# A change to a kernel

A Trainium2 kernel in Tile for eight cores. Each change is traced through the code before it is run; then its result is given, and at the end why.

## The inputs

From the reference program:

~~~python
kernel_name = 'mk_prb_d1_jaxref_r4_f2f730'
~~~

The reference program's inputs, by name, type and shape, before any split over the cores:

~~~text
L0_attn_x: bfloat16 [16, 512, 256]
L0_attn_Wq: bfloat16 [256, 256]
L0_attn_Wk: bfloat16 [256, 256]
L0_attn_Wv: bfloat16 [256, 256]
L0_attn_Wo: bfloat16 [256, 256]
L0_ffn_router_w: bfloat16 [32, 256]
L0_ffn_router_bias: bfloat16 [32]
L0_ffn_gate_w: bfloat16 [32, 128, 256]
L0_ffn_up_w: bfloat16 [32, 128, 256]
L0_ffn_down_w: bfloat16 [32, 256, 128]
L0_ffn_sgate_w: bfloat16 [512, 256]
L0_ffn_sup_w: bfloat16 [512, 256]
L0_ffn_sdown_w: bfloat16 [256, 512]
~~~

## The kernel

This version passes the check below.

~~~python
import math
from contextlib import ExitStack
from concourse import mybir, bass
from concourse.libnrt import ArmIdentity, get_dma_mask_from_physical
BF = mybir.dt.bfloat16
F32 = mybir.dt.float32
I32 = mybir.dt.int32
U32 = mybir.dt.uint32
U16 = mybir.dt.uint16
F16 = mybir.dt.float16
A = mybir.ActivationFunctionType
OP = mybir.AluOpType
AX = mybir.AxisListType
GRP = [list(range(8))]
def input_shard_spec():
    return {"L0_attn_x": (("core_a", "core_b", "hbm"), None, None)}
def kernel(tc, ins, outs):
    nc = tc.nc
    out = outs[0]
    x_d = ins["L0_attn_x"][:, :, :].rearrange("b t d -> (b t) d")
    w_d = {k: ins["L0_" + k] for k in ("attn_Wq", "attn_Wk", "attn_Wv", "attn_Wo", "ffn_router_w", "ffn_router_bias",
                                       "ffn_gate_w", "ffn_up_w", "ffn_down_w", "ffn_sgate_w", "ffn_sup_w", "ffn_sdown_w")}
    with tc.sbuf_pool(name="c", bufs=1) as cp, tc.sbuf_pool(name="w", bufs=2) as wp:
        xt = cp.tile([128, 8, 256], BF, name="xt")
        for b in range(2):
            nc.sync.dma_start(out=xt[:, 4 * b:4 * b + 4, :], in_=x_d[512 * b:512 * b + 512, :].rearrange("(j p) d -> p j d", p=128))
        def load_n(eng, name, src, c, tag=None):
            t = (wp.tile([128, c, src.shape[1]], BF, name=name, tag=tag, bufs=12) if tag else
                 cp.tile([128, c, src.shape[1]], BF, name=name))
            eng.dma_start(out=t[:], in_=src.rearrange("(c p) d -> p c d", p=128))
            return t
        rw = cp.tile([32, 256], BF, name="rw")
        nc.sync.dma_start(out=rw[:], in_=w_d["ffn_router_w"][:, :])
        rb = cp.tile([128, 32], BF, name="rb")
        nc.sync.dma_start(out=rb[:], in_=w_d["ffn_router_bias"][:].partition_broadcast(128))
        wkN = load_n(nc.scalar, "wkN", w_d["attn_Wk"][:, :], 2)
        wqN = load_n(nc.scalar, "wqN", w_d["attn_Wq"][:, :], 2)
        wvN = load_n(nc.scalar, "wvN", w_d["attn_Wv"][:, :], 2)
        dum = cp.tile([128, 1], F32, name="dum")
        nc.vector.memset(dum[:], 0.0)
        nc.scalar.activation(dum[:], dum[:], A.Sin)
        xT = cp.tile([128, 2, 1024], BF, name="xT")
        for c in range(2):
            nc.sync.dma_start_transpose(out=xT[:, c, :], in_=x_d[:, c * 128:(c + 1) * 128])
        gT = cp.tile([128, 2, 4096], BF, name="gT")
        uT = cp.tile([128, 2, 4096], BF, name="uT")
        dT = cp.tile([128, 1, 8192], BF, name="dT")
        g_d = w_d["ffn_gate_w"][:, :, :].rearrange("e h d -> (e h) d")
        u_d = w_d["ffn_up_w"][:, :, :].rearrange("e h d -> (e h) d")
        d_d = w_d["ffn_down_w"][:, :, :].rearrange("e d h -> (e d) h")
        for o in range(4):
            for (t, src) in ((gT, g_d), (uT, u_d)):
                for c in range(2):
                    nc.sync.dma_start_transpose(out=t[:, c, 1024 * o:1024 * o + 1024], in_=src[1024 * o:1024 * o + 1024, c * 128:(c + 1) * 128])
            for c in range(2):
                r = 2048 * o + 1024 * c
                nc.sync.dma_start_transpose(out=dT[:, 0, r:r + 1024], in_=d_d[r:r + 1024, :])
        sgN = load_n(nc.sync, "sgN", w_d["ffn_sgate_w"][:, :], 4, "xg")
        suN = load_n(nc.sync, "suN", w_d["ffn_sup_w"][:, :], 4, "xg")
        sdN = load_n(nc.sync, "sdN", w_d["ffn_sdown_w"][:, :], 2, "xg")
        woN = load_n(nc.sync, "woN", w_d["attn_Wo"][:, :], 2)
        z = cp.tile([128, 128], BF, name="z")
        nc.vector.memset(z[:], 0.0)
        ident = cp.tile([128, 128], BF, name="ident")
        nc.gpsimd.affine_select(out=ident[:], in_=z[:], pattern=[[-1, 128]], compare_op=OP.not_equal, fill=1.0,
                                base=0, channel_multiplier=1)
        pi = cp.tile([128, 2], I32, name="pi")
        nc.gpsimd.iota(pi[:, 0:1], pattern=[[0, 1]], base=0, channel_multiplier=1)
        ti = wp.tile([128, 512], I32, name="ti", tag="y")
        nc.gpsimd.iota(ti[:], pattern=[[1, 512]], base=0, channel_multiplier=0)
        ones = cp.tile([128, 128], BF, name="ones")
        nc.vector.memset(ones[:], 1.0)
        cmask = cp.tile([128, 128], BF, name="cmask")
        nc.gpsimd.affine_select(out=cmask[:], in_=ones[:], pattern=[[1, 128]], compare_op=OP.is_ge, fill=0.0,
                                base=0, channel_multiplier=-1)
        onh = cp.tile([128, 128], F16, name="onh")
        nc.vector.memset(onh[:], 1.0)
        tri = cp.tile([128, 128], F16, name="tri")
        nc.gpsimd.affine_select(out=tri[:], in_=onh[:], pattern=[[1, 128]], compare_op=OP.is_gt, fill=0.0,
                                base=0, channel_multiplier=-1)
        pm = cp.tile([128, 2], I32, name="pm")
        nc.vector.tensor_scalar(out=pm[:, 0:1], in0=pi[:, 0:1], scalar1=7, scalar2=None, op0=OP.bitwise_and)
        nc.vector.tensor_scalar(out=pm[:, 1:2], in0=pi[:, 0:1], scalar1=16, scalar2=None, op0=OP.bitwise_and)
        pf = cp.tile([128, 4], F32, name="pf")
        nc.vector.tensor_scalar(out=pf[:, 0:1], in0=pm[:, 0:1], scalar1=-0.125, scalar2=None, op0=OP.mult)
        nc.vector.tensor_scalar(out=pf[:, 1:2], in0=pm[:, 1:2], scalar1=-0.25 / 16, scalar2=0.25,
                                op0=OP.mult, op1=OP.add)
        nc.vector.memset(pf[:, 2:3], 10000.0)
        ve = cp.tile([128, 8], F32, name="ve")
        mh = cp.tile([128, 4], F32, name="mh")
        nc.vector.memset(mh[:], -0.5)
        nc.gpsimd.tensor_tensor(out=pf[:, 3:4], in0=pf[:, 2:3], in1=pf[:, 0:1], op=OP.pow)
        nc.vector.tensor_scalar(out=pf[:, 3:4], in0=pf[:, 3:4], scalar1=1.0 / (2 * math.pi), scalar2=None, op0=OP.mult)
        ang = wp.tile([128, 512], F32, name="ang", tag="y")
        nc.vector.tensor_scalar(out=ang[:], in0=ti[:], scalar1=pf[:, 3:4], scalar2=pf[:, 1:2], op0=OP.mult, op1=OP.add)
        cs = cp.tile([128, 512], F32, name="cs")
        nc.vector.tensor_scalar(out=cs[:], in0=ang[:], scalar1=12582912.0, scalar2=None, op0=OP.add)
        const_last = nc.vector.scalar_tensor_tensor(out=ang[:], in0=cs[:], scalar=12582912.0, in1=ang[:], op0=OP.subtract, op1=OP.subtract)
        id2i = cp.tile([128, 16], I32, name="id2i")
        nc.gpsimd.iota(id2i[:], pattern=[[256, 4], [0, 4]], base=0, channel_multiplier=2)
        id2 = cp.tile([128, 16], F16, name="id2")
        nc.vector.tensor_copy(out=id2[:], in_=id2i[:])
        iorep = cp.tile([128, 128, 16], F16, name="iorep")
        m16a = cp.tile([128, 8], F16, name="m16a")
        m16 = cp.tile([128, 8], F16, name="m16")
        s16 = cp.tile([128, 8, 16], F16, name="s16")
        s16r = cp.tile([128, 16], F32, name="s16r")
        fold = cp.tile([128, 4, 2, 16], BF, name="fold")
        i4 = ident[:].rearrange("p (a b c) -> p a b c", a=4, b=2)
        foldm = fold[:].rearrange("p a b c -> p (a b c)")
        wqE = cp.tile([128, 2, 512], BF, name="wqE")
        wkE = cp.tile([128, 2, 512], BF, name="wkE")
        wvT = cp.tile([128, 2, 256], BF, name="wvT")
        woT = cp.tile([128, 2, 256], BF, name="woT")
        sgT = cp.tile([128, 2, 512], BF, name="sgT")
        suT = cp.tile([128, 2, 512], BF, name="suT")
        sdT = cp.tile([128, 4, 256], BF, name="sdT")
        rwT = cp.tile([128, 2, 32], BF, name="rwT")
        xn = cp.tile([128, 8, 256], BF, name="xn")
        xnT = cp.tile([128, 2, 512, 2], BF, name="xnT")
        vaug = cp.tile([128, 8, 16, 17], BF, name="vaug")
        res = xn
        acc = cp.tile([128, 8, 256], F32, name="acc")
        st = cp.tile([128, 8, 6], F32, name="st")
        mv = cp.tile([128, 8, 2], F32, name="mv")
        rstd = cp.tile([128, 8], F32, name="rstd")
        nmr = cp.tile([128, 8], F32, name="nmr")
        idx = cp.tile([128, 2, 32, 8], U16, name="idx")
        swr = cp.tile([128, 32], F32, name="swr")
        rbf = cp.tile([128, 32], F32, name="rbf")
        sli = cp.tile([128, 8, 4], I32, name="sli")
        dg = cp.tile([128, 8, 128, 4], BF, name="dg")
        RL = cp.tile([128, 2, 4, 4, 4], F32, name="RL")
        with tc.psum_pool(name="pS", bufs=2) as pS, tc.psum_pool(name="pY", bufs=1) as pY, tc.psum_pool(name="pO", bufs=1) as pO, \
                tc.tile_pool(name="dr", bufs=1, space=bass.MemoryType.DRAM) as dr, ExitStack() as stk:
            gu_cm = ExitStack()
            pM = gu_cm.enter_context(tc.psum_pool(name="pM", bufs=2))
            yd = [dr.tile([4096, 256], BF, name="yd%d" % b) for b in range(2)]
            dve_last = [None]
            rts = {}
            s4s = {}
            pool_last = [None]
            def layernorm(b):
                js = slice(4 * b, 4 * b + 4)
                for j in range(4 * b, 4 * b + 4):
                    nc.vector.bn_stats(out=st[:, j, :], in_=xt[:, j, :])
                    nc.vector.bn_aggr(out=mv[:, j, :], in_=st[:, j, :])
                nc.vector.tensor_scalar(out=ve[:, js], in0=mv[:, js, 1], scalar1=1e-5, scalar2=None, op0=OP.add)
                pool_last[0] = nc.gpsimd.tensor_tensor(out=rstd[:, js], in0=ve[:, js], in1=mh[:, 0:4], op=OP.pow)
                nc.vector.scalar_tensor_tensor(out=nmr[:, js], in0=mv[:, js, 0], scalar=-1.0, in1=rstd[:, js], op0=OP.mult, op1=OP.mult)
            def PP(b):
                return pY
            def TG(b):
                return "y"
            def normalize(b):
                for j in range(4 * b, 4 * b + 4):
                    (nc.gpsimd if b else nc.vector).tensor_scalar(out=xn[:, j, :], in0=xt[:, j, :], scalar1=rstd[:, j:j + 1], scalar2=nmr[:, j:j + 1],
                                            op0=OP.mult, op1=OP.add)
                for kt in range(2):
                    pt = (pY if b else pS).tile([128, 4, 128], BF, name="pt", tag="y" if b else "s")
                    for j in range(4):
                        nc.tensor.transpose(pt[:, j, :], xn[:, 4 * b + j, kt * 128:(kt + 1) * 128], ident[:])
                    if True:
                        nc.scalar.activation(xnT[:, b, :, kt], pt[:].rearrange("p j t -> p (j t)"), A.Copy)
            def load_router():
                pt = pY.tile([128, 2, 32], BF, name="ptr", tag="y")
                for kt in range(2):
                    nc.tensor.transpose(pt[:, kt, :], rw[:, kt * 128:(kt + 1) * 128], ident[0:32, 0:32])
                nc.vector.tensor_copy(out=rwT[:], in_=pt[:])
                ps = pY.tile([128, 32], F32, name="psr", tag="y")
                for kt in range(2):
                    nc.tensor.matmul(ps[:], lhsT=ones[:], rhs=rwT[:, kt, :], start=kt == 0, stop=kt == 1)
                nc.vector.tensor_copy(out=swr[:], in_=ps[:])
                nc.vector.tensor_copy(out=rbf[:], in_=rb[:])
            def wtrans(src, nr, nk, pool, tag):
                pt = pool.tile([128, nk, nr * 128], BF, name="ptw", tag=tag)
                for k in range(nk):
                    for r in range(nr):
                        nc.tensor.transpose(pt[:, k, r * 128:r * 128 + 128], src[:, r, k * 128:k * 128 + 128], ident[:])
                return pt
            def ext(src, dst):
                pt = wtrans(src, 2, 2, pS, "s")
                v = pt[:].rearrange("p k (h i) -> p (k h) i", h=16)
                d = dst[:].rearrange("p k (h i) -> p (k h) i", h=16)
                nc.scalar.activation(d[:, :, 0:16], v[:, :, :], A.Copy)
                nc.scalar.activation(d[:, :, 16:24], v[:, :, 8:16], A.Copy, scale=-1.0)
                nc.scalar.activation(d[:, :, 24:32], v[:, :, 0:8], A.Copy)
            def wcopy(src, dst, nr, nk, pool, tag):
                pt = wtrans(src, nr, nk, pool, tag)
                nc.scalar.activation(dst[:], pt[:], A.Copy)
            def route(b, mid=None):
                js = slice(4 * b, 4 * b + 4)
                def bj(t):
                    return t.unsqueeze(1).to_broadcast([128, 4, 32])
                def be(t):
                    return t.unsqueeze(2).to_broadcast([128, 4, 32])
                pr = PP(b).tile([128, 4, 32], F32, name="pr", tag=TG(b))
                for j in range(4):
                    for kt in range(2):
                        nc.tensor.matmul(pr[:, j, :], lhsT=xT[:, kt, (4 * b + j) * 128:(4 * b + j + 1) * 128], rhs=rwT[:, kt, :],
                                         start=kt == 0, stop=kt == 1)
                t1 = wp.tile([128, 4, 32], F32, name="t1")
                lg = wp.tile([128, 4, 32], F32, name="lg")
                nc.vector.tensor_tensor(out=t1[:], in0=bj(swr[:]), in1=be(nmr[:, js]), op=OP.mult)
                nc.vector.tensor_tensor(out=t1[:], in0=t1[:], in1=bj(rbf[:]), op=OP.add)
                nc.vector.tensor_tensor(out=lg[:], in0=pr[:], in1=be(rstd[:, js]), op=OP.mult)
                nc.vector.tensor_tensor(out=lg[:], in0=lg[:], in1=t1[:], op=OP.add)
                mx = wp.tile([128, 4], F32, name="mx")
                nc.vector.tensor_reduce(out=mx[:], in_=lg[:], axis=AX.X, op=OP.max)
                lgl = nc.vector.tensor_tensor(out=lg[:], in0=lg[:], in1=be(mx[:]), op=OP.subtract)
                ex = wp.tile([128, 4, 32], F32, name="ex")
                nc.scalar.activation(ex[:], lg[:], A.Exp)
                if mid is not None:
                    with tc.issue_after(lgl.ins):
                        mid()
                v8 = wp.tile([128, 4, 8], F32, name="v8")
                i8x = wp.tile([128, 4, 8], U32, name="i8x")
                for j in range(4):
                    nc.vector.max(out=v8[:, j, :], in_=ex[:, j, :])
                for j in range(4):
                    nc.vector.max_index(out=i8x[:, j, :], in_max=v8[:, j, :], in_values=ex[:, j, :])
                ek = wp.tile([128, 4, 4], F16, name="ek")
                nc.vector.tensor_copy(out=ek[:], in_=i8x[:, :, 0:4])
                ohe = wp.tile([128, 32, 16], F16, name="ohe")
                nc.vector.tensor_tensor(out=ohe[:], in0=iorep[:, 0:32, :],
                                        in1=ek[:].rearrange("p j k -> p (j k)").unsqueeze(1).to_broadcast([128, 32, 16]), op=OP.is_equal)
                mk2 = wp.tile([128, 32, 4, 2], F16, name="mk2")
                o4 = ohe[:].rearrange("p e (j k) -> p e j k", j=4)
                nc.vector.tensor_tensor(out=mk2[:], in0=o4[:, :, :, 0:2], in1=o4[:, :, :, 2:4], op=OP.add)
                msk = wp.tile([128, 32, 4], F16, name="msk")
                nc.vector.tensor_tensor(out=msk[:], in0=mk2[:, :, :, 0], in1=mk2[:, :, :, 1], op=OP.add)
                prk = PP(b).tile([128, 4, 32], F32, name="prk", tag=TG(b))
                for jj in range(4):
                    for j2 in range(jj + 1):
                        nc.tensor.matmul(prk[:, jj, :], lhsT=tri[:] if j2 == jj else onh[:], rhs=msk[:, :, j2],
                                         start=j2 == 0, stop=j2 == jj)
                ohid = wp.tile([128, 32, 16], F16, name="ohid")
                nc.vector.tensor_tensor(out=ohid[:], in0=ohe[:], in1=id2[:].unsqueeze(1).to_broadcast([128, 32, 16]), op=OP.mult)
                rk1 = wp.tile([128, 32, 4, 4], F16, name="rk1")
                nc.vector.tensor_tensor(out=rk1[:], in0=ohe[:].rearrange("p e (j k) -> p e j k", j=4),
                                        in1=prk[:].rearrange("p j e -> p e j").unsqueeze(3).to_broadcast([128, 32, 4, 4]), op=OP.mult)
                rk = wp.tile([128, 16], F32, name="rk")
                nc.vector.tensor_reduce(out=rk[:], in_=rk1[:].rearrange("p e j k -> p (j k) e"), axis=AX.X, op=OP.add)
                rkh = wp.tile([128, 16], F16, name="rkh")
                nc.vector.tensor_copy(out=rkh[:], in_=rk[:])
                ohc = wp.tile([128, 128, 16], F16, name="ohc", tag="hs")
                nc.vector.tensor_tensor(out=ohc[:], in0=iorep[:], in1=rkh[:].unsqueeze(1).to_broadcast([128, 128, 16]), op=OP.is_equal)
                plt = PP(b).tile([128, 32], F32, name="plt", tag=TG(b))
                for jk in range(16):
                    nc.tensor.matmul(plt[:], lhsT=ohc[:, :, jk], rhs=ohid[:, :, jk], start=jk == 0, stop=jk == 15)
                lm = wp.tile([128, 8, 32], F16, name="lm")
                nc.vector.tensor_tensor(out=lm[:], in0=plt[:].unsqueeze(1).to_broadcast([128, 8, 32]),
                                        in1=m16[:].unsqueeze(2).to_broadcast([128, 8, 32]), op=OP.mult)
                pix = PP(b).tile([128, 8, 32], F32, name="pix", tag=TG(b))
                nc.tensor.matmul(pix[:].rearrange("p a e -> p (a e)"), lhsT=s16[:].rearrange("p a c -> p (a c)"),
                                 rhs=lm[:].rearrange("p a e -> p (a e)"), start=True, stop=True)
                dve_last[0] = nc.vector.tensor_copy(out=idx[:, b].rearrange("p e a -> p a e"), in_=pix[:])
                sl = wp.tile([128, 16], F32, name="sl")
                nc.vector.scalar_tensor_tensor(out=sl[:], in0=ek[:].rearrange("p j k -> p (j k)"), scalar=128.0, in1=rk[:], op0=OP.mult, op1=OP.add)
                nc.vector.tensor_scalar(out=sli[:, js, :], in0=sl[:].rearrange("p (j k) -> p j k", j=4), scalar1=4095.0, scalar2=None, op0=OP.min)
                rts[b] = (ex, v8, msk, rk)
                return ex, v8, ek, rk
            def route_tail(b, ex, v8, ek, rk):
                js = slice(4 * b, 4 * b + 4)
                zz = wp.tile([128, 4], F32, name="zz")
                nc.vector.tensor_reduce(out=zz[:], in_=ex[:], axis=AX.X, op=OP.add)
                s4 = wp.tile([128, 4], F32, name="s4")
                nc.vector.tensor_reduce(out=s4[:], in_=v8[:, :, 0:4], axis=AX.X, op=OP.add)
                nc.vector.scalar_tensor_tensor(out=s4[:], in0=zz[:], scalar=1e-12, in1=s4[:], op0=OP.mult, op1=OP.max)
                nc.vector.reciprocal(out=s4[:], in_=s4[:])
                s4s[b] = s4
                wk = wp.tile([128, 4, 4], BF, name="wk")
                nc.vector.tensor_tensor(out=wk[:], in0=v8[:, :, 0:4], in1=s4[:].unsqueeze(2).to_broadcast([128, 4, 4]), op=OP.mult)
                for j in range(4):
                    nc.vector.tensor_tensor(out=dg[:, 4 * b + j], in0=idrep[:], in1=wk[:, j, :].unsqueeze(1).to_broadcast([128, 128, 4]), op=OP.mult)
            def vproj(b):
                pv = pS.tile([128, 4, 256], F32, name="pv", tag="s")
                for j in range(4):
                    for kt in range(2):
                        nc.tensor.matmul(pv[:, j, :], lhsT=xnT[:, b, j * 128:j * 128 + 128, kt],
                                         rhs=wvT[:, kt, :], start=kt == 0, stop=kt == 1)
                nc.scalar.activation(vaug[:, 4 * b:4 * b + 4, :, 0:16], pv[:].rearrange("p j (h i) -> p j h i", h=16), A.Copy)
            act_last = [None]
            cnt = [0]
            def swiglu(o, p, n):
                th = wp.tile([128, 256], BF, name="th", bufs=3)
                act_last[0] = nc.scalar.activation(th[:, 0:n], p[:, 0, 0:n], A.Silu)
                nc.vector.tensor_tensor(out=o, in0=th[:, 0:n], in1=p[:, 1, 0:n], op=OP.mult)
            def moe_group(b, q):
                xg = wp.tile([128, 512, 2], BF, name="xg", bufs=12)
                nc.gpsimd.indirect_copy(xg[:], xnT[:, b], idx[:, b, 4 * q:4 * q + 4, :].rearrange("p e a -> p (e a)"),
                                        i_know_this_is_slow=True)
                y = wp.tile([128, 4, 256], BF, name="y")
                py = pS.tile([128, 4, 256], F32, name="py", tag="s")
                for e2 in range(2):
                    p = pM.tile([128, 2, 256], F32, name="gu", tag="gu")
                    for (s, w) in ((0, gT), (1, uT)):
                        for ee in range(2):
                            e4 = 2 * e2 + ee
                            e = 4 * q + e4
                            for kt in range(2):
                                nc.tensor.matmul(p[:, s, ee * 128:ee * 128 + 128], lhsT=w[:, kt, e * 128:e * 128 + 128],
                                                 rhs=xg[:, e4 * 128:e4 * 128 + 128, kt], start=kt == 0, stop=kt == 1)
                    hh = wp.tile([128, 256], BF, name="hh", bufs=3)
                    swiglu(hh[:], p, 256)
                    for ee in range(2):
                        e = 4 * q + 2 * e2 + ee
                        nc.tensor.matmul(py[:, 2 * e2 + ee, :], lhsT=hh[:, ee * 128:ee * 128 + 128], rhs=dT[:, 0, e * 256:e * 256 + 256],
                                         start=True, stop=True)
                    if e2 == 0:
                        nc.scalar.activation(y[:, 0:2, :], py[:, 0:2, :], A.Copy)
                    else:
                        nc.vector.tensor_copy(out=y[:, 2:4, :], in_=py[:, 2:4, :])
                nc.sync.dma_start(out=yd[b][512 * q:512 * q + 512, :].rearrange("(e c) d -> c e d", e=4), in_=y[:])
            qs, ks = {}, {}
            def qk(b, g, src=None):
                gs = slice(g * 128, (g + 1) * 128) if isinstance(g, int) else bass.ds(g * 128, 128)
                if b == 0 and src is None:
                    pk = pM.tile([128, 512], F32, name="pk", tag="gu")[:]
                    pq = pM.tile([128, 512], F32, name="pq", tag="gu")[:]
                else:
                    p = pS.tile([128, 2, 512], F32, name="pqk", tag="s")
                    pk, pq = p[:, 0, :], p[:, 1, :]
                for (p, w) in ((pk, wkE), (pq, wqE)):
                    for kt in range(2):
                        nc.tensor.matmul(p, lhsT=w[:, kt, gs], rhs=xnT[:, b, :, kt] if src is None else src[:, :, kt], start=kt == 0, stop=kt == 1)
                kc = wp.tile([128, 512], BF, name="kc")
                qs[b, str(g)] = wp.tile([128, 512], BF, name="qs", tag="qs" if src is None else "xg", bufs=4 if src is None else 12)
                ks[b, str(g)] = wp.tile([128, 512], BF, name="ks", tag="ks" if src is None else "xg", bufs=4 if src is None else 12)
                nc.vector.tensor_tensor(out=kc[:], in0=pk, in1=cs[:], op=OP.mult)
                nc.vector.tensor_tensor(out=qs[b, str(g)][:], in0=pq, in1=cs[:], op=OP.mult)
                p2 = pO.tile([128, 512], F32, name="pk2", tag="o")
                nc.tensor.matmul(p2[:], lhsT=foldm, rhs=kc[:], start=True, stop=True)
                nc.scalar.activation(ks[b, str(g)][:], p2[:], A.Copy)
                return qs[b, str(g)], ks[b, str(g)]
            def attn_group(b, g):
                k_, q_ = ks[b, str(g)], qs[b, str(g)]
                E = wp.tile([128, 4, 1280], BF, name="E")
                eo = [0, 512, 1024, 896]
                def score(dst, h, j):
                    nc.tensor.matmul(dst, lhsT=k_[32 * h:32 * h + 32, 128 * j:128 * j + 128],
                                     rhs=q_[32 * h:32 * h + 32, 128 * j:512], start=True, stop=True)
                for js, n in (((0,), 512), ((1, 3), 512), ((2,), 256)):
                    for hp in range(2):
                        cnt[0] += 1
                        if b and cnt[0] % 3 == 2:
                            ps = p3.tile([128, 2, 512], F32, name="ps", tag="s3")
                        else:
                            ps = pS.tile([128, 2, 512], F32, name="ps", tag="s")
                        o = 0
                        for j in js:
                            for h2 in range(2):
                                score(ps[:, h2, o:o + 512 - 128 * j], 2 * hp + h2, j)
                            o += 512 - 128 * j
                        act_last[0] = nc.scalar.activation(E[:, 2 * hp:2 * hp + 2, eo[js[0]]:eo[js[0]] + n], ps[:, :, 0:n], A.Exp, scale=0.25)
                for j in range(4):
                    nc.vector.tensor_tensor(out=E[:, :, eo[j]:eo[j] + 128], in0=E[:, :, eo[j]:eo[j] + 128],
                                            in1=cmask[:].unsqueeze(1).to_broadcast([128, 4, 128]), op=OP.mult)
                po = pO.tile([128, 4, 4, 17], F32, name="po", tag="o")
                for i in range(4):
                    for h in range(4):
                        for j in range(i + 1):
                            c0 = eo[j] + 128 * (i - j)
                            nc.tensor.matmul(po[:, i, h, :], lhsT=E[:, h, c0:c0 + 128],
                                             rhs=vaug[:, 4 * b + j, 4 * g + h, :], start=j == 0, stop=j == i)
                rl = RL[:, b, g]
                nc.vector.reciprocal(out=rl, in_=po[:, :, :, 16])
                nc.vector.tensor_tensor(out=osb[:, b, :, 4 * g:4 * g + 4, :], in0=po[:, :, :, 0:16],
                                        in1=rl.unsqueeze(3).to_broadcast([128, 4, 4, 16]), op=OP.mult)
            def shared(b):
                hs = wp.tile([128, 4, 512], BF, name="hs")
                for c in range(4):
                    for h in range(2):
                        p = pM.tile([128, 2, 256], F32, name="gu", tag="gu")
                        for (s, w) in ((0, sgT), (1, suT)):
                            for kt in range(2):
                                nc.tensor.matmul(p[:, s, :], lhsT=w[:, kt, c * 128:c * 128 + 128],
                                                 rhs=xnT[:, b, h * 256:h * 256 + 256, kt], start=kt == 0, stop=kt == 1)
                        swiglu(hs[:, c, h * 256:h * 256 + 256], p, 256)
                return hs
            def base(b, hs, yks=None, tiles=range(4)):
                for i in tiles:
                    pc = pY.tile([128, 256], F32, name="pc", tag="y")
                    ts = slice(i * 128, i * 128 + 128)
                    mm = [(hs[:, c, ts], sdT[:, c, :]) for c in range(4)]
                    if yks is not None:
                        mm += [(dg[:, 4 * b + i, :, k], yks[i][:, k, :]) for k in range(4)]
                    for n, (l, r) in enumerate(mm):
                        nc.tensor.matmul(pc[:], lhsT=l, rhs=r, start=n == 0, stop=n == len(mm) - 1)
                    nc.vector.tensor_tensor(out=acc[:, 4 * b + i, :], in0=pc[:], in1=xt[:, 4 * b + i, :], op=OP.add)
            def final(b):
                oT = wp.tile([128, 2, 512], BF, name="oT", bufs=1)
                for kt in range(2):
                    pt = pO.tile([128, 4, 128], BF, name="pt", tag="o")
                    for i in range(4):
                        nc.tensor.transpose(pt[:, i, :], osb[:, b, i, 8 * kt:8 * kt + 8, :], ident[:])
                    nc.vector.tensor_copy(out=oT[:, kt, :], in_=pt[:].rearrange("p j t -> p (j t)"))
                for i in range(0, 4, 2):
                    pf2 = (pY if i else pO).tile([128, 2, 256], F32, name="pf2", tag="y" if i else "o")
                    for ii in range(2):
                        ts = slice((i + ii) * 128, (i + ii) * 128 + 128)
                        for kt in range(2):
                            nc.tensor.matmul(pf2[:, ii, :], lhsT=oT[:, kt, ts], rhs=woT[:, kt, :], start=kt == 0, stop=kt == 1)
                    nc.vector.tensor_tensor(out=res[:, 4 * b + i:4 * b + i + 2, :], in0=pf2[:], in1=acc[:, 4 * b + i:4 * b + i + 2, :], op=OP.add)
            def guard(b):
                ck = wp.tile([128, 80], F32, name="ck")
                rl = RL[:, b].rearrange("p g i h -> p (g i h)")
                nc.vector.tensor_scalar(out=ck[:, 64:80], in0=rts[b][3][:], scalar1=127.5, scalar2=None, op0=OP.is_lt)
                nc.vector.tensor_scalar(out=ck[:, 0:64], in0=rl, scalar1=1e-25, scalar2=None, op0=OP.is_ge)
                nc.vector.scalar_tensor_tensor(out=ck[:, 0:64], in0=rl, scalar=1e25, in1=ck[:, 0:64], op0=OP.is_le, op1=OP.mult)
                cn = wp.tile([128, 1], F32, name="cn")
                nc.vector.tensor_reduce(out=cn[:], in_=ck[:], axis=AX.X, op=OP.add)
                cb = wp.tile([128, 1], BF, name="cb")
                nc.vector.tensor_copy(out=cb[:], in_=cn[:])
                pg = pY.tile([1, 1], F32, name="pg", tag="y")
                nc.tensor.matmul(pg[:], lhsT=cb[:], rhs=ones[:, 0:1], start=True, stop=True)
                ci = wp.tile([1, 1], I32, name="ci")
                nc.vector.tensor_scalar(out=ci[:], in0=pg[:], scalar1=10239.5, scalar2=None, op0=OP.is_ge)
                return nc.values_load(ci[:], min_val=0, max_val=1)
            def fallback(b, hs):
                wd = wp.tile([128, 4, 32], F32, name="wd", bufs=1)
                ex, v8, msk, rk = rts[b]
                nc.vector.tensor_tensor(out=wd[:], in0=ex[:], in1=msk[:].rearrange("p e j -> p j e"), op=OP.mult)
                nc.vector.tensor_tensor(out=wd[:], in0=wd[:], in1=s4s[b][:].unsqueeze(2).to_broadcast([128, 4, 32]), op=OP.mult)
                base(b, hs)
                kio = wp.tile([128, 512], I32, name="kio", tag="y")
                nc.gpsimd.iota(kio[:], pattern=[[1, 512]], base=0, channel_multiplier=0)
                kif = wp.tile([128, 512], F32, name="kif", tag="y")
                nc.vector.tensor_copy(out=kif[:], in_=kio[:])
                thi = wp.tile([128, 4], I32, name="thi", bufs=1)
                nc.gpsimd.iota(thi[:], pattern=[[128, 4]], base=0, channel_multiplier=1)
                thr = wp.tile([128, 4], F32, name="thr", bufs=1)
                nc.vector.tensor_copy(out=thr[:], in_=thi[:])
                with tc.For_i(0, 4) as g:
                    q_, k_ = qk(b, g, xnT[:, b])
                    vg = wp.tile([128, 4, 4, 17], BF, name="vg", tag="th", bufs=3)
                    nc.vector.tensor_copy(out=vg[:], in_=vaug[:, 4 * b:4 * b + 4, bass.ds(g * 4, 4), :])
                    with tc.For_i(0, 4) as i:
                        neg = wp.tile([128, 512], F32, name="neg", tag="E")
                        nc.vector.tensor_scalar(out=neg[:], in0=kif[:], scalar1=thr[:, bass.ds(i, 1)], scalar2=-1e30, op0=OP.is_gt, op1=OP.mult)
                        qi = wp.tile([128, 128], BF, name="qi", tag="th", bufs=3)
                        nc.vector.tensor_copy(out=qi[:], in_=q_[:, bass.ds(i * 128, 128)])
                        og = wp.tile([128, 4, 16], BF, name="og", tag="th", bufs=3)
                        for h in range(4):
                            hs = slice(32 * h, 32 * h + 32)
                            ps = pS.tile([128, 512], F32, name="ps", tag="s")
                            nc.tensor.matmul(ps[:], lhsT=qi[hs, :], rhs=k_[hs, :], start=True, stop=True)
                            sm = wp.tile([128, 512], F32, name="sm", tag="E")
                            nc.vector.tensor_tensor(out=sm[:], in0=ps[:], in1=neg[:], op=OP.add)
                            mx = wp.tile([128, 1], F32, name="amx")
                            nc.vector.tensor_reduce(out=mx[:], in_=sm[:], axis=AX.X, op=OP.max)
                            nm = wp.tile([128, 1], F32, name="anm")
                            nc.gpsimd.tensor_scalar(out=nm[:], in0=mx[:], scalar1=-0.25, scalar2=None, op0=OP.mult)
                            P = wp.tile([128, 512], BF, name="P", tag="hh", bufs=3)
                            nc.scalar.activation(P[:], sm[:], A.Exp, bias=nm[:], scale=0.25)
                            pt = pY.tile([128, 4, 128], BF, name="pt", tag="y")
                            for j in range(4):
                                nc.tensor.transpose(pt[:, j, :], P[:, 128 * j:128 * j + 128], ident[:])
                            PT = wp.tile([128, 4, 128], BF, name="PT", tag="hh", bufs=3)
                            nc.scalar.activation(PT[:], pt[:], A.Copy)
                            po = pO.tile([128, 17], F32, name="po", tag="o")
                            for j in range(4):
                                nc.tensor.matmul(po[:], lhsT=PT[:, j, :], rhs=vg[:, j, h, :], start=j == 0, stop=j == 3)
                            rl = wp.tile([128, 1], F32, name="arl")
                            nc.vector.reciprocal(out=rl[:], in_=po[:, 16:17])
                            nc.scalar.activation(og[:, h, :], po[:, 0:16], A.Copy, scale=rl[:])
                        nc.vector.tensor_copy(out=osb[:, b, bass.ds(i, 1), bass.ds(g * 4, 4), :].rearrange("p i h d -> p (i h) d"), in_=og[:])
                with tc.For_i(0, 32) as e:
                    we = wp.tile([128, 4], F32, name="we")
                    nc.vector.tensor_copy(out=we[:], in_=wd[:, :, bass.ds(e, 1)].rearrange("p i e -> p (i e)"))
                    gu = wp.tile([128, 2, 2, 128], BF, name="gue", tag="xg", bufs=12)
                    nc.vector.tensor_copy(out=gu[:, 0], in_=gT[:, :, bass.ds(e * 128, 128)])
                    nc.vector.tensor_copy(out=gu[:, 1], in_=uT[:, :, bass.ds(e * 128, 128)])
                    de = wp.tile([128, 256], BF, name="de", tag="xg", bufs=12)
                    nc.vector.tensor_copy(out=de[:], in_=dT[:, 0, bass.ds(e * 256, 256)])
                    for h in range(2):
                        p = pS.tile([128, 2, 512], F32, name="gu", tag="s")
                        for s in range(2):
                            for kt in range(2):
                                nc.tensor.matmul(p[:, s, 0:256], lhsT=gu[:, s, kt, :],
                                                 rhs=xnT[:, b, h * 256:h * 256 + 256, kt], start=kt == 0, stop=kt == 1)
                        hh = wp.tile([128, 256], BF, name="hh", tag="hh", bufs=3)
                        th = wp.tile([128, 256], BF, name="th", bufs=3)
                        nc.scalar.activation(th[:], p[:, 0, 0:256], A.Tanh, scale=0.5)
                        sg = wp.tile([128, 256], F32, name="sg", tag="E")
                        nc.vector.scalar_tensor_tensor(out=sg[:], in0=th[:], scalar=1.0, in1=p[:, 0, 0:256], op0=OP.add, op1=OP.mult)
                        nc.vector.scalar_tensor_tensor(out=hh[:], in0=sg[:], scalar=0.5, in1=p[:, 1, 0:256], op0=OP.mult, op1=OP.mult)
                        for ii in range(2):
                            i = 2 * h + ii
                            py = pY.tile([128, 256], F32, name="py", tag="y")
                            nc.tensor.matmul(py[:], lhsT=hh[:, 128 * ii:128 * ii + 128], rhs=de[:], start=True, stop=True)
                            ac = acc[:, 4 * b + i, :]
                            nc.vector.scalar_tensor_tensor(out=ac, in0=py[:], scalar=we[:, i:i + 1], in1=ac, op0=OP.mult, op1=OP.add)
                final(b)
            last = [None]
            def gather(b):
                yks = []
                for i in range(4):
                    yk = wp.tile([128, 4, 256], BF, name="yk", tag="xg", bufs=12)
                    yks.append(yk)
                    for k in range(4):
                        last[0] = nc.gpsimd.indirect_dma_start(out=yk[:, k, :], out_offset=None, in_=yd[b][:, :],
                                                               in_offset=bass.IndirectOffsetOnAxis(ap=sli[:, 4 * b + i, k:k + 1], axis=0))
                return yks
            nc.scalar.activation(cs[:], ang[:], A.Sin, scale=-6.2831845)
            nc.vector.tensor_reduce(out=s16r[:], in_=ident[:].rearrange("p (a b) -> p b a", a=8), axis=AX.X, op=OP.add)
            nc.vector.tensor_copy(out=s16[:], in_=s16r[:].unsqueeze(1).to_broadcast([128, 8, 16]))
            for s in range(2):
                const_last = nc.vector.tensor_tensor(out=fold[:, :, s, :], in0=i4[:, :, 0, :], in1=i4[:, :, 1, :], op=OP.add)
            ext(wkN, wkE)
            ext(wqN, wqE)
            with tc.issue_after(const_last.ins):
                layernorm(0)
                load_router()
            rstd0 = pool_last[0]
            normalize(0)
            wcopy(wvN, wvT, 2, 2, pO, "o")
            with tc.issue_after(rstd0.ins):
                nc.gpsimd.memset(vaug[:, :, :, 16], 1.0)
                nc.gpsimd.tensor_copy(out=iorep[:], in_=ti[:, 0:128].unsqueeze(2).to_broadcast([128, 128, 16]))
                idrep = cp.tile([128, 128, 4], BF, name="idrep")
                nc.gpsimd.affine_select(out=m16a[:], in_=onh[:, 0:8], pattern=[[-16, 8]], compare_op=OP.is_ge, fill=0.0,
                                        base=0, channel_multiplier=1)
                nc.gpsimd.affine_select(out=m16[:], in_=m16a[:], pattern=[[16, 8]], compare_op=OP.is_ge, fill=0.0,
                                        base=15, channel_multiplier=-1)
            osb = wp.tile([128, 2, 4, 16, 16], BF, name="osb", bufs=1)
            qk(0, 0)
            vproj(0)
            rt0 = route(0, lambda: layernorm(1))
            idx0 = dve_last[0]
            qk(0, 1)
            attn_group(0, 0)
            with tc.issue_after(idx0.ins):
                rt1 = route(1)
            normalize(1)
            for g in range(1, 4):
                if g < 3:
                    qk(0, g + 1)
                attn_group(0, g)
            with tc.issue_after(act_last[0].ins):
                for q in range(8):
                    moe_group(0, q)
                wcopy(sgN, sgT, 4, 2, pO, "o")
                wcopy(suN, suT, 4, 2, pO, "o")
                wcopy(sdN, sdT, 2, 4, pO, "o")
                wcopy(woN, woT, 2, 2, pO, "o")
                hs0 = shared(0)
                for q in range(8):
                    moe_group(1, q)
                hs1 = shared(1)
            silu_last = act_last[0]
            gu_cm.close()
            p3 = stk.enter_context(tc.psum_pool(name="p3", bufs=1))
            yA = gather(0)
            yB = gather(1)
            tc.hold_ready_signals(GRP, behind=last[0].ins)
            nc.scalar.activation(idrep[:], ident[:].unsqueeze(2).to_broadcast([128, 128, 4]), A.Copy)
            vproj(1)
            qk(1, 0)
            qk(1, 1)
            with tc.issue_after(dve_last[0].ins):
                route_tail(0, *rt0)
                route_tail(1, *rt1)
            qk(1, 2)
            qk(1, 3)
            base(0, hs0, yA)
            final(0)
            PA = {}
            for k in range(128):
                a = ArmIdentity(k, n=128)
                PA[a.logical] = a.pa
            pid = nc.sync.partition_id()
            def send(pieces):
                for arm in tc.SwitchCoreId([mybir.EngineType.Pool]):
                    r = arm.logical % 8
                    t = PA[arm.logical - r]
                    m = get_dma_mask_from_physical(arm.pa.phys, t.phys)
                    for (d, j0, n, sem) in pieces:
                        cc.remote_dma(d[:, r], res[:, j0:j0 + n, :], remote_sem=sem, pid=t.pnc,
                                      routing_id=t.rid, dma_engine_mask=m)
                    if r == 0:
                        tot = 0
                        for s in range(8):
                            tot += bin(get_dma_mask_from_physical(PA[arm.logical + s].phys, t.phys)).count("1")
                        for (d, j0, n, sem) in pieces:
                            cc.wait_inc(sem, tot, acquire=[d])
                with tc.If(pid == 0):
                    for (d, j0, n, sem) in pieces:
                        bb, j1 = j0 // 4, j0 % 4
                        nc.sync.dma_start(out=out[:, :, :].rearrange("(r b) t d -> b r (t d)", b=2)[bb, :, 32768 * j1:32768 * (j1 + n)].rearrange("r (a f) -> r a f", a=8),
                                          in_=obuf[bb, :, j1:j1 + n].rearrange("r j p d -> r (j p d)").rearrange("r (a f) -> r a f", a=8))
            obuf = nc.dram_tensor("obuf", [2, 8, 4, 128, 256], BF)
            dA, dB = [obuf[b].rearrange("r j p d -> p r j d") for b in range(2)]
            with tc.collective(replica_groups=GRP, shared_outs=[obuf[:, :, :, :, :]], sems=3) as cc:
                for g in range(4):
                    with tc.issue_after(silu_last.ins):
                        attn_group(1, g)
                    if g == 0:
                        ok = guard(0)
                        with tc.If(ok < 1, preferred_fallthrough_block=False):
                            fallback(0, hs0)
                        send([(dA, 0, 4, cc.sems[0])])
                    if g in (1, 2):
                        base(1, hs1, yB, (2 * g - 2, 2 * g - 1))
                ok = guard(1)
                final(1)
                with tc.If(ok < 1, preferred_fallthrough_block=False):
                    fallback(1, hs1)
                send([(dB[:, :, 0:2], 4, 2, cc.sems[1]), (dB[:, :, 2:4], 6, 2, cc.sems[2])])
~~~

## The check

Each version is built for the chip and then run in the instruction-level simulator with its race detector on. The run must end, and the outputs must be finite and agree with the reference within bounds. A version can fail by a data race, a semaphore race, a deadlock, NaN or inf, wrong values, a read of memory that it has not written, or a refusal by the build. The simulator fills memory that was never written with NaN and refuses most reads of bytes that still belong to an earlier tile. Tile gives a tile its slot at its first write; tiles of one tag take their slots in the order in which the code first writes them, while other ready work may be reordered; a deadlock over slots is found when the kernel is built. The race detector takes semaphore waits and drains, with what follows from them, as order. Queue order serves between TensorE's matmuls and transposes, except in the row-tile case below; on another engine it does not order a compute instruction's write after an earlier compute instruction's read, whatever the distance. It also counts as data races, when nothing orders them, two engines on one PSUM bank and 32-partition quadrant, reads included; two matmuls from different row tiles of one tiling mode into one bank and quadrant; and two Pool instructions in which different Q7 cores both read or both write the same 16 partitions, the cores being counted from each operand's start partition. A wait on an engine's compute instruction covers its earlier compute instructions. Most reads of SBUF or PSUM bytes last written under another tensor's name are refused, padding included.

## Change 1, to the kernel above

~~~diff
--- before.py
+++ after.py
@@ -333,10 +333,11 @@
                 nc.tensor.matmul(p2[:], lhsT=foldm, rhs=kc[:], start=True, stop=True)
                 nc.scalar.activation(ks[b, str(g)][:], p2[:], A.Copy)
                 return qs[b, str(g)], ks[b, str(g)]
-            def attn_group(b, g):
+            Es = {}
+            eo = [0, 512, 1024, 896]
+            def scores(b, g):
                 k_, q_ = ks[b, str(g)], qs[b, str(g)]
-                E = wp.tile([128, 4, 1280], BF, name="E")
-                eo = [0, 512, 1024, 896]
+                E = Es[b, g] = wp.tile([128, 4, 1280], BF, name="E")
                 def score(dst, h, j):
                     nc.tensor.matmul(dst, lhsT=k_[32 * h:32 * h + 32, 128 * j:128 * j + 128],
                                      rhs=q_[32 * h:32 * h + 32, 128 * j:512], start=True, stop=True)
@@ -356,6 +357,8 @@
                 for j in range(4):
                     nc.vector.tensor_tensor(out=E[:, :, eo[j]:eo[j] + 128], in0=E[:, :, eo[j]:eo[j] + 128],
                                             in1=cmask[:].unsqueeze(1).to_broadcast([128, 4, 128]), op=OP.mult)
+            def pv_group(b, g):
+                E = Es[b, g]
                 po = pO.tile([128, 4, 4, 17], F32, name="po", tag="o")
                 for i in range(4):
                     for h in range(4):
@@ -388,13 +391,16 @@
                     for n, (l, r) in enumerate(mm):
                         nc.tensor.matmul(pc[:], lhsT=l, rhs=r, start=n == 0, stop=n == len(mm) - 1)
                     nc.vector.tensor_tensor(out=acc[:, 4 * b + i, :], in0=pc[:], in1=xt[:, 4 * b + i, :], op=OP.add)
-            def final(b):
-                oT = wp.tile([128, 2, 512], BF, name="oT", bufs=1)
-                for kt in range(2):
-                    pt = pO.tile([128, 4, 128], BF, name="pt", tag="o")
-                    for i in range(4):
-                        nc.tensor.transpose(pt[:, i, :], osb[:, b, i, 8 * kt:8 * kt + 8, :], ident[:])
-                    nc.vector.tensor_copy(out=oT[:, kt, :], in_=pt[:].rearrange("p j t -> p (j t)"))
+            oTs = {}
+            def out_t(b, kt):
+                if kt == 0:
+                    oTs[b] = wp.tile([128, 2, 512], BF, name="oT", bufs=1)
+                pt = pO.tile([128, 4, 128], BF, name="pt", tag="o")
+                for i in range(4):
+                    nc.tensor.transpose(pt[:, i, :], osb[:, b, i, 8 * kt:8 * kt + 8, :], ident[:])
+                nc.vector.tensor_copy(out=oTs[b][:, kt, :], in_=pt[:].rearrange("p j t -> p (j t)"))
+            def proj(b):
+                oT = oTs[b]
                 for i in range(0, 4, 2):
                     pf2 = (pY if i else pO).tile([128, 2, 256], F32, name="pf2", tag="y" if i else "o")
                     for ii in range(2):
@@ -402,6 +408,10 @@
                         for kt in range(2):
                             nc.tensor.matmul(pf2[:, ii, :], lhsT=oT[:, kt, ts], rhs=woT[:, kt, :], start=kt == 0, stop=kt == 1)
                     nc.vector.tensor_tensor(out=res[:, 4 * b + i:4 * b + i + 2, :], in0=pf2[:], in1=acc[:, 4 * b + i:4 * b + i + 2, :], op=OP.add)
+            def final(b):
+                out_t(b, 0)
+                out_t(b, 1)
+                proj(b)
             def guard(b):
                 ck = wp.tile([128, 80], F32, name="ck")
                 rl = RL[:, b].rearrange("p g i h -> p (g i h)")
@@ -436,7 +446,7 @@
                     vg = wp.tile([128, 4, 4, 17], BF, name="vg", tag="th", bufs=3)
                     nc.vector.tensor_copy(out=vg[:], in_=vaug[:, 4 * b:4 * b + 4, bass.ds(g * 4, 4), :])
                     with tc.For_i(0, 4) as i:
-                        neg = wp.tile([128, 512], F32, name="neg", tag="E")
+                        neg = wp.tile([128, 512], F32, name="neg", tag="xg", bufs=12)
                         nc.vector.tensor_scalar(out=neg[:], in0=kif[:], scalar1=thr[:, bass.ds(i, 1)], scalar2=-1e30, op0=OP.is_gt, op1=OP.mult)
                         qi = wp.tile([128, 128], BF, name="qi", tag="th", bufs=3)
                         nc.vector.tensor_copy(out=qi[:], in_=q_[:, bass.ds(i * 128, 128)])
@@ -445,7 +455,7 @@
                             hs = slice(32 * h, 32 * h + 32)
                             ps = pS.tile([128, 512], F32, name="ps", tag="s")
                             nc.tensor.matmul(ps[:], lhsT=qi[hs, :], rhs=k_[hs, :], start=True, stop=True)
-                            sm = wp.tile([128, 512], F32, name="sm", tag="E")
+                            sm = wp.tile([128, 512], F32, name="sm", tag="xg", bufs=12)
                             nc.vector.tensor_tensor(out=sm[:], in0=ps[:], in1=neg[:], op=OP.add)
                             mx = wp.tile([128, 1], F32, name="amx")
                             nc.vector.tensor_reduce(out=mx[:], in_=sm[:], axis=AX.X, op=OP.max)
@@ -482,7 +492,7 @@
                         hh = wp.tile([128, 256], BF, name="hh", tag="hh", bufs=3)
                         th = wp.tile([128, 256], BF, name="th", bufs=3)
                         nc.scalar.activation(th[:], p[:, 0, 0:256], A.Tanh, scale=0.5)
-                        sg = wp.tile([128, 256], F32, name="sg", tag="E")
+                        sg = wp.tile([128, 256], F32, name="sg", tag="xg", bufs=12)
                         nc.vector.scalar_tensor_tensor(out=sg[:], in0=th[:], scalar=1.0, in1=p[:, 0, 0:256], op0=OP.add, op1=OP.mult)
                         nc.vector.scalar_tensor_tensor(out=hh[:], in0=sg[:], scalar=0.5, in1=p[:, 1, 0:256], op0=OP.mult, op1=OP.mult)
                         for ii in range(2):
@@ -529,14 +539,16 @@
             rt0 = route(0, lambda: layernorm(1))
             idx0 = dve_last[0]
             qk(0, 1)
-            attn_group(0, 0)
+            scores(0, 0)
             with tc.issue_after(idx0.ins):
                 rt1 = route(1)
             normalize(1)
             for g in range(1, 4):
                 if g < 3:
                     qk(0, g + 1)
-                attn_group(0, g)
+                scores(0, g)
+                pv_group(0, g - 1)
+            pv_group(0, 3)
             with tc.issue_after(act_last[0].ins):
                 for q in range(8):
                     moe_group(0, q)
@@ -592,18 +604,25 @@
             obuf = nc.dram_tensor("obuf", [2, 8, 4, 128, 256], BF)
             dA, dB = [obuf[b].rearrange("r j p d -> p r j d") for b in range(2)]
             with tc.collective(replica_groups=GRP, shared_outs=[obuf[:, :, :, :, :]], sems=3) as cc:
-                for g in range(4):
-                    with tc.issue_after(silu_last.ins):
-                        attn_group(1, g)
-                    if g == 0:
-                        ok = guard(0)
-                        with tc.If(ok < 1, preferred_fallthrough_block=False):
-                            fallback(0, hs0)
-                        send([(dA, 0, 4, cc.sems[0])])
-                    if g in (1, 2):
-                        base(1, hs1, yB, (2 * g - 2, 2 * g - 1))
+                with tc.issue_after(silu_last.ins):
+                    scores(1, 0)
+                    scores(1, 1)
+                pv_group(1, 0)
+                ok = guard(0)
+                with tc.If(ok < 1, preferred_fallthrough_block=False):
+                    fallback(0, hs0)
+                send([(dA, 0, 4, cc.sems[0])])
+                scores(1, 2)
+                pv_group(1, 1)
+                base(1, hs1, yB, (0, 1))
+                scores(1, 3)
+                pv_group(1, 2)
+                out_t(1, 0)
+                base(1, hs1, yB, (2, 3))
+                pv_group(1, 3)
                 ok = guard(1)
-                final(1)
+                out_t(1, 1)
+                proj(1)
                 with tc.If(ok < 1, preferred_fallthrough_block=False):
                     fallback(1, hs1)
                 send([(dB[:, :, 0:2], 4, 2, cc.sems[1]), (dB[:, :, 2:4], 6, 2, cc.sems[2])])
~~~

### Trace

1. The diff, hunk by hunk.
   - `attn_group` becomes `scores(b, g)` (tag "E", PSUM tags "s" and "s3") and `pv_group(b, g)` (`pO` tag "o", `RL`, `osb`). `eo` moves outward, and the dict `Es` carries the tile.
   - `final` becomes `out_t(b, kt)` and `proj(b)`, with the dict `oTs` carrying tile "oT", bufs=1.
   - In `fallback`, `neg`, `sm` and `sg` move from tag "E" to tag "xg", bufs=12.
   - The batch 0 loop now runs scores one group ahead of `pv_group`.
   - The collective block is unrolled with the same shift. `out_t(1, 0)` comes early, and `issue_after(silu_last.ins)` covers only `scores(1, 0)` and `scores(1, 1)`.

2. New names. `Es[b, g]` is set inside `scores` and read in `pv_group`. The order for batch 0 is s0, s1, p0, s2, p1, s3, p2, p3. For batch 1 it is s0, s1, p0, s2, p1, s3, p2, p3. Every pv follows its scores. `eo` is defined before both functions run. `osb` and `p3` are closure names, bound before the first calls that use them.

3. "E" slots. `wp` has bufs=2, and a tile holds 4*1280*2 = 10240 bytes per partition. First trip: E(0,0) takes one slot and E(0,1) the other, then `pv_group(0, 0)` reads E(0,0). Middle trip: E(0,2) needs the slot of E(0,0), whose last reader, `pv_group(0, 0)`, stands earlier in the code. Last trip: E(0,3) waits for `pv_group(0, 1)`, also earlier. For batch 1, E(1,0) needs `pv_group(0, 2)`, E(1,1) needs `pv_group(0, 3)`, E(1,2) needs `pv_group(1, 0)`, and E(1,3) needs `pv_group(1, 1)`. No write waits for a reader placed after it, so there is no slot cycle.

4. PSUM tag "o", bufs=1. In batch 0 after the first qk calls the sequence is: `pk2` of qk(0,2), `po` of p0, `pk2` of qk(0,3), `po` of p1, p2, p3, then the `wcopy` tiles. Each `pk2` is drained by `nc.scalar.activation(ks[b, str(g)][:], p2[:], A.Copy)`, and each `po` by the reciprocal and multiply on VectorE. Neither drain needs a later "o" tile. In batch 1 the order is p0, p1, p2, `pt` of `out_t(1, 0)`, p3, `pt` of `out_t(1, 1)`, `pf2`. `pt` is drained by the copy into `oTs[b][:, kt, :]`. No cycle forms here.

5. Could scores and pv collide in a bank? `ps` lives in `pS` (two 4 KiB slots, four banks) or `p3` (4 KiB, two banks), and `po` is in `pO`'s one bank. With `pY` at one bank the total is eight once `gu_cm.close()` has released `pM`; before that `pM` holds two banks and `p3` does not exist. The Trainium skill's PSUM page gives eight 2 KiB banks per partition. The split changes no tile sizes.

6. Row tiles. `score` uses partitions 32h, and the destination `ps[:, h2, ...]` gives each head of the pair its own 2 KiB bank. Within one bank, js=(1, 3) repeats the same head. Reuse by another head waits for the Exp that reads the slot, which itself waited for those matmuls. The pv matmuls now issued between score groups contract 128 partitions into `pO`, a separate bank.

7. The early `out_t(1, 0)` reads `osb[:, 1, i, 0:8]`. `pv_group` writes heads 4g to 4g+3, so heads 0 to 7 come from g=0 and g=1, both issued before it. `out_t(1, 1)` reads heads 8 to 15, from p2 and p3, and p3 precedes `guard(1)`. Could p2 or p3 overwrite what `out_t(1, 0)` reads? They write heads 8 to 15, so the regions are disjoint.

8. "oT", bufs=1. `oTs[1]` is first written at `out_t(1, 0)` and last read in `proj(1)`. Between them stand `base(1, hs1, yB, (2, 3))`, `pv_group(1, 3)` and `guard(1)`, none of which allocates "oT". The earlier user, `final(0)`, or `final(0)` inside the first `If`, is finished by then. `fallback(1, hs1)` calls `final(1)` after `proj(1)` and makes a fresh tile. `proj` reads both kt halves, written by both `out_t` calls.

9. The first `If`. E(1,1) is now live across `fallback(0, hs0)`, because `pv_group(1, 1)` reads it afterwards. If `neg` and the four `sm` tiles still shared "E", only one slot would be free and `neg` would pin it. The hunk moves them to "xg", so the question passes to that tag.

10. "xg" inside `fallback(0)`: 12 slots. The four `yB` tiles are live, since `base(1, hs1, yB, ...)` follows. `yA` was consumed by `base(0, hs0, yA)` before the collective. Eight slots remain. In the g loop `qs` and `ks` take two, leaving six. One inner iteration needs `neg` plus four `sm`, five in all even if none were recycled. In the e loop `gue`, `de` and two `sg` need four. The pool suffices. Sizes: `neg`, `sm` and `sg` hold at most 512*4 = 2048 bytes, while `xg` is 512*2*2 = 2048 and `yk` 4*256*2 = 2048. The slot does not grow, and "E" stays at 10240 bytes.

11. Stale bytes in "xg"? `neg` and `sm` are written over all 512 columns before being read. `sg` is written over its 256 columns and read over the same. The readers are the VectorE and ScalarE instructions of the same tiles, and all operands remain SBUF or PSUM operands those engines may access.

12. Guards. `guard(0)` reads `RL[:, 0]`; its four writers are p0 to p3 of batch 0, all finished in code order before the collective. `guard(1)` reads `RL[:, 1]` after `pv_group(1, 3)`. Both still count 80 per partition, 10240 in all, against `10239.5`.

13. Ordering edges. `act_last[0]` after the batch 0 loop is still the last Exp of group 3, because `pv_group` sets no `act_last`. The removed `issue_after(silu_last.ins)` on groups 2 and 3 was an ordering edge only. Their data comes from qs, ks and vaug, whose dependencies are tracked. In the code they also stand after the first `If`.

14. `cnt` alternation: scores run in group order 0 to 3 as before, so the `cnt[0] % 3 == 2` choice of `p3` is unchanged, and `p3` is entered before `scores(1, 0)`.

15. Sends. The first send still follows `fallback(0)`, and reads `res[:, 0:4]`. Later `proj(1)` writes `res[:, 4:8]`, which is disjoint. The last send follows `proj(1)` and `fallback(1)`. Semaphores and totals are untouched.

16. Weighing. No step found a fault. The riskiest new access is E(1,1) kept live across the conditional fallback, together with the extra "xg" demand inside loops. It is closed by `tag="xg", bufs=12`, with five needed of six free. The forecast is a pass, with a small remainder for a slot deadlock in the fallback's loops.

Verdict before the run: it passes the check (chance of passing: 85 in 100).

### Result

The version deadlocked.

~~~text
concourse.bass_interp.DeadlockException: Deadlock detected!
Tile qs_2084 (needed by I-2030, BassTileConditionalBlock from kernel.py::612) is waiting for a slot of tag 'xg' of pool 'w' (bufs=12); only 4 of that tag's slots are held (by yk_1685, yk_1698, yk_1711, yk_1724), but this control-flow block can't start until as many are free as its body uses.
Tile ps_2985 (needed by I-2986, InstMatmult from kernel.py::342) is waiting for a slot of tag 's3' of pool 'p3' (bufs=1); all of that tag's slots are held by ps_2969.
If the tiles on a line above must be live at the same time, raise bufs= for their tag or give some of them another tag.
Core 0, ins I-2289, BassTileSwitchBlock from kernel.py::586 deadlocked waiting for instruction I-2288, InstTensorTensor from kernel.py::410 to complete in instruction I-2289
Core 0, ins I-2289, BassTileSwitchBlock from kernel.py::586 deadlocked waiting for instruction I-2282, InstTensorTensor from kernel.py::410 to complete in instruction I-2289
Core 0, ins I-2866, BassTileConditionalBlock from kernel.py::599 deadlocked waiting for instruction I-2810, InstRemoteWaitInc from kernel.py::598 to complete in instruction I-2866
Core 0, ins I-2866, BassTileConditionalBlock from kernel.py::599 deadlocked waiting for instruction I-2615, InstRemoteWaitInc from kernel.py::598 to complete in instruction I-2866
~~~

## Trying a fix

Step 10 found this tag but counted peaks. The message says the block of `I-2030`, whose first `xg` tile is `qs_2084`, needs as many free slots as its body uses. The four `yk` tiles of `yB` are held, so 8 of 12 are free. The body of `fallback(0, hs0)` has `qs`, `ks`, `neg`, four `sm`, `gue`, `de` and two `sg`: 11 tiles. The three lines moved to `tag="xg", bufs=12` raised this from 4. The `s3` line likely follows: `ps_2985` and `ps_2969` fit `scores(1, 3)`, behind the unstarted block, as do the sends. A repair has to bring the body to at most 8 without taking an "E" slot, which `E(1,1)` needs. The heads can share one `sm` and the two halves one `sg`, giving 7. No tag grows, so SBUF use is unchanged.

~~~diff
--- before.py
+++ after.py
@@ -452,9 +452,9 @@
                         nc.vector.tensor_copy(out=qi[:], in_=q_[:, bass.ds(i * 128, 128)])
                         og = wp.tile([128, 4, 16], BF, name="og", tag="th", bufs=3)
+                        sm = wp.tile([128, 512], F32, name="sm", tag="xg", bufs=12)
                         for h in range(4):
                             hs = slice(32 * h, 32 * h + 32)
                             ps = pS.tile([128, 512], F32, name="ps", tag="s")
                             nc.tensor.matmul(ps[:], lhsT=qi[hs, :], rhs=k_[hs, :], start=True, stop=True)
-                            sm = wp.tile([128, 512], F32, name="sm", tag="xg", bufs=12)
                             nc.vector.tensor_tensor(out=sm[:], in0=ps[:], in1=neg[:], op=OP.add)
                             mx = wp.tile([128, 1], F32, name="amx")
@@ -484,4 +484,5 @@
                     de = wp.tile([128, 256], BF, name="de", tag="xg", bufs=12)
                     nc.vector.tensor_copy(out=de[:], in_=dT[:, 0, bass.ds(e * 256, 256)])
+                    sg = wp.tile([128, 256], F32, name="sg", tag="xg", bufs=12)
                     for h in range(2):
                         p = pS.tile([128, 2, 512], F32, name="gu", tag="s")
@@ -493,5 +494,4 @@
                         th = wp.tile([128, 256], BF, name="th", bufs=3)
                         nc.scalar.activation(th[:], p[:, 0, 0:256], A.Tanh, scale=0.5)
-                        sg = wp.tile([128, 256], F32, name="sg", tag="xg", bufs=12)
                         nc.vector.scalar_tensor_tensor(out=sg[:], in0=th[:], scalar=1.0, in1=p[:, 0, 0:256], op0=OP.add, op1=OP.mult)
                         nc.vector.scalar_tensor_tensor(out=hh[:], in0=sg[:], scalar=0.5, in1=p[:, 1, 0:256], op0=OP.mult, op1=OP.mult)
~~~

The body now names `qs`, `ks`, `neg`, `sm`, `gue`, `de` and `sg`, 7 tiles against 8 free slots, so the first `If` can start while `yB` and `E(1,1)` stay live. Each rewrite of `sm` or `sg` must wait for the readers of the previous round, an order that Tile tracks on the tile. The remaining risk is a second slot fault around the block, hidden so far behind the `s3` line; a pass is the likelier outcome. Chance of passing: 85 in 100.

The patched version passed the check.

The run confirms that 7 "xg" tiles fit, and the `s3` line is gone though no score line was touched; the patched version was not run on a chip. The patch cures the fault for the check and keeps the early scores. It gives up separate `sm` tiles for the four heads and separate `sg` tiles for the two halves. Neither hoist was tested alone; by the message's rule the `sm` hoist alone would bring the body to 8 and the `sg` hoist alone to 10. The sentence that a repair "has to" bring the body to at most 8 without an "E" slot is too strict: the message also names a larger `bufs=`, and one of the two "E" slots is free once `pv_group(1, 0)` has read its tile. No other place needs mending.

## Why change 1 failed

The message gives the rule, up to `bufs`: a block starts only when as many slots of a tag are free as its whole body uses for new tiles, or `bufs` where that is smaller. The readers of `yB` stand after the block, and their `pc` tiles queue behind the block's own tag "y" tiles of `pY`, so block and readers wait on each other. Before the change `neg`, `sm` and `sg` rotated on the two slots of "E", which no tile needed across the block.

On a chip. The build stops while the instructions are being ordered, so no program exists and nothing reaches a chip.

The trace in hindsight. Step 10 went wrong. It found eight free slots correctly, then judged the demand loop by loop: "In the g loop `qs` and `ks` take two, leaving six", then "five in all", then "four" for the e loop. It assumed that slots released in the first loop count again for the second. Its own figures, 2 + 5 + 4, already exceed eight.

The printed code showed both halves: `yB` must outlive the block because `base(1, hs1, yB, (0, 1))` comes later and its `pc` tiles queue behind the block's own tag "y" tiles, and every new "xg" tile stands inside one `tc.If`.

Step 4 listed the batch 1 order on tag "o" without the tiles that `fallback(0, hs0)` first writes between p0 and p1. Its "No cycle forms here" therefore never considered that later groups queue behind the block. Step 16 repeated the wrong margin, "five needed of six free".

To carry over. When tiles inside a conditional block move to a tag shared with tiles live across it, add up that tag's tiles over the whole body, unrolled loops included, and compare the sum, or `bufs` where that is smaller, with the slots free at the block's start. Check whether the holders' readers stand after the block.
